# Short GpSimd power instructions into a small scratch tile, interleaved with the indirect row gathers of both edge stages

A Trainium2 kernel in raw Bass, reviewed for correctness before it was run.

## The reference

~~~python
import numpy as np
import jax
import jax.numpy as jnp
def _softmax(x, axis=-1):
    return jax.nn.softmax(x, axis=axis)
def _gelu(x):
    return jax.nn.gelu(x, approximate=True)
def _silu(x):
    return jax.nn.silu(x)
def _sigmoid(x):
    return jax.nn.sigmoid(x)
def _layernorm(x, axis=-1, eps=1e-05):
    m = jnp.mean(x, axis=axis, keepdims=True)
    v = jnp.var(x, axis=axis, keepdims=True)
    return (x - m) / jnp.sqrt(v + eps)
def _scatter_add(tgt, idx, src, axis=0):
    return tgt.at[idx].add(src)
def _segment_sum(src, seg, n):
    return jax.ops.segment_sum(src, seg, n)
kernel_name = 'mk_gps_d1_gnn_r8_82fce6'
def setup_inputs(seed: int=0):
    np.random.seed(seed)
    _w = jnp.asarray
    def _rec_inputs():
        import jax
        import jax.numpy as jnp
        _gk = jax.random.key(seed)
        x = -0.0003713 + 1 * jax.random.normal(jax.random.fold_in(_gk, 1), (6250, 256), jnp.float32)
        _s = jax.random.randint(jax.random.fold_in(_gk, 2), (50000,), 0, 6250, jnp.int32)
        _d = jax.random.randint(jax.random.fold_in(_gk, 3), (50000,), 0, 6250, jnp.int32)
        _loop = jnp.arange(6250, dtype=jnp.int32)
        src = jnp.concatenate([_s, _d, _loop])
        dst = jnp.concatenate([_d, _s, _loop])
        _o = jnp.argsort(dst, stable=True)
        src = src[_o]
        dst = dst[_o]
        edge_attr_16 = 0.000254156 + 0.999948 * jax.random.normal(jax.random.fold_in(_gk, 11), (106250, 16), jnp.float32)
        return (x, src, dst, edge_attr_16)
    x, src, dst, edge_attr_16 = _rec_inputs()
    def _L0_gnn_setup():
        import jax, jax.numpy as jnp
        import numpy as np
        N = 6250
        E = 100000
        F = 256
        H = 8
        C1 = 32
        C2 = 32
        ED = 16
        NEG_SLOPE = 0.2
        def gat_conv(x, src, dst, edge_attr, W, att_src, att_dst, W_e, att_e, bias, n_nodes):
            Hh, C = att_src.shape
            xp = (x @ W).reshape(-1, Hh, C)
            a_src = jnp.einsum('nhc,hc->nh', xp, att_src)
            a_dst = jnp.einsum('nhc,hc->nh', xp, att_dst)
            w_e = jnp.einsum('dhc,hc->dh', W_e.reshape(-1, Hh, C), att_e)
            a_edge = edge_attr @ w_e
            alpha = a_src[src] + a_dst[dst] + a_edge
            alpha = jax.nn.leaky_relu(alpha, NEG_SLOPE)
            m = jax.lax.stop_gradient(jax.ops.segment_max(alpha, dst, num_segments=n_nodes))
            ex = jnp.exp(alpha - m[dst])
            denom = jax.ops.segment_sum(ex, dst, num_segments=n_nodes)
            alpha = ex / (denom[dst] + 1e-16)
            msg = xp[src] * alpha[:, :, None]
            out = jax.ops.segment_sum(msg, dst, num_segments=n_nodes)
            return out.reshape(n_nodes, Hh * C) + bias
        key = jax.random.key(seed)
        ks = jax.random.split(key, 16)
        s = 0.05
        f32 = jnp.float32
        return {'x': jax.random.normal(ks[0], (N, F), f32), 'edge_index': jax.random.randint(ks[1], (2, E), 0, N, dtype=jnp.int32), 'edge_attr': jax.random.normal(ks[2], (E, ED), f32), 'W1': jax.random.normal(ks[3], (F, H * C1), f32) * s, 'att_src1': jax.random.normal(ks[4], (H, C1), f32) * s, 'att_dst1': jax.random.normal(ks[5], (H, C1), f32) * s, 'W_e1': jax.random.normal(ks[6], (ED, H * C1), f32) * s, 'att_e1': jax.random.normal(ks[7], (H, C1), f32) * s, 'b1': jnp.zeros((H * C1,), f32), 'W2': jax.random.normal(ks[8], (H * C1, H * C2), f32) * s, 'att_src2': jax.random.normal(ks[9], (H, C2), f32) * s, 'att_dst2': jax.random.normal(ks[10], (H, C2), f32) * s, 'W_e2': jax.random.normal(ks[11], (ED, H * C2), f32) * s, 'att_e2': jax.random.normal(ks[12], (H, C2), f32) * s, 'b2': jnp.zeros((H * C2,), f32)}
    _L0_gnn_all = _L0_gnn_setup()
    _L0_gnn_in = {k: v for k, v in _L0_gnn_all.items() if k in ('W1', 'att_src1', 'att_dst1', 'W_e1', 'att_e1', 'b1', 'W2', 'att_src2', 'att_dst2', 'W_e2', 'att_e2', 'b2')}
    del _L0_gnn_all
    def _L0_mix_setup():
        import math
        import jax, jax.numpy as jnp
        import numpy as np
        EPS_DIV = 1e-07
        EPS_NORM = 1e-12
        def _l2_normalize(x, axis):
            n = jnp.sqrt(jnp.sum(x * x, axis=axis, keepdims=True))
            return x / jnp.maximum(n, EPS_NORM)
        key = jax.random.key(seed)
        ks = jax.random.split(key, 5)
        b, N, C = (8, 512, 256)
        x = jax.random.normal(ks[0], (b, N, C), dtype=jnp.float32)
        W_qkv = jax.random.normal(ks[1], (C, 3 * C), dtype=jnp.float32) * (1.0 / math.sqrt(C))
        b_qkv = jax.random.normal(ks[2], (3 * C,), dtype=jnp.float32) * 0.02
        W_out = jax.random.normal(ks[3], (C, C), dtype=jnp.float32) * (1.0 / math.sqrt(C))
        b_out = jax.random.normal(ks[4], (C,), dtype=jnp.float32) * 0.02
        return {'x': x, 'W_qkv': W_qkv, 'b_qkv': b_qkv, 'W_out': W_out, 'b_out': b_out}
    _L0_mix_all = _L0_mix_setup()
    _L0_mix_in = {k: v for k, v in _L0_mix_all.items() if k in ('W_qkv', 'b_qkv', 'W_out', 'b_out')}
    del _L0_mix_all
    def _L0_ffn_setup():
        import jax, jax.numpy as jnp
        import numpy as np
        E, D, H, TOP_K = (6, 256, 256, 2)
        ROUTER_H = D // 2
        key = jax.random.key(seed)
        ks = jax.random.split(key, 12)
        s = 1.0 / np.sqrt(D)
        sh = 1.0 / np.sqrt(H)
        sr = 1.0 / np.sqrt(ROUTER_H)
        return {'features': jax.random.normal(ks[0], (8, 512, D), dtype=jnp.float32), 'router_w1': jax.random.uniform(ks[1], (D, ROUTER_H), jnp.float32, -s, s), 'router_b1': jnp.zeros((ROUTER_H,), jnp.float32), 'router_w2': jax.random.uniform(ks[2], (ROUTER_H, E), jnp.float32, -sr, sr), 'router_b2': jnp.zeros((E,), jnp.float32), 'expert_w1': jax.random.uniform(ks[3], (E, D, H), jnp.float32, -s, s), 'expert_b1': jnp.zeros((E, H), jnp.float32), 'expert_w2': jax.random.uniform(ks[4], (E, H, H), jnp.float32, -sh, sh), 'expert_b2': jnp.zeros((E, H), jnp.float32), 'expert_w3': jax.random.uniform(ks[5], (E, H, D), jnp.float32, -sh, sh), 'expert_b3': jnp.zeros((E, D), jnp.float32)}
    _L0_ffn_all = _L0_ffn_setup()
    _L0_ffn_in = {k: v for k, v in _L0_ffn_all.items() if k in ('router_w1', 'router_b1', 'router_w2', 'router_b2', 'expert_w1', 'expert_b1', 'expert_w2', 'expert_b2', 'expert_w3', 'expert_b3')}
    del _L0_ffn_all
    return {'x': x, 'src': src, 'dst': dst, 'edge_attr_16': edge_attr_16, 'L0_gnn_W1': _L0_gnn_in['W1'], 'L0_gnn_att_src1': _L0_gnn_in['att_src1'], 'L0_gnn_att_dst1': _L0_gnn_in['att_dst1'], 'L0_gnn_W_e1': _L0_gnn_in['W_e1'], 'L0_gnn_att_e1': _L0_gnn_in['att_e1'], 'L0_gnn_b1': _L0_gnn_in['b1'], 'L0_gnn_W2': _L0_gnn_in['W2'], 'L0_gnn_att_src2': _L0_gnn_in['att_src2'], 'L0_gnn_att_dst2': _L0_gnn_in['att_dst2'], 'L0_gnn_W_e2': _L0_gnn_in['W_e2'], 'L0_gnn_att_e2': _L0_gnn_in['att_e2'], 'L0_gnn_b2': _L0_gnn_in['b2'], 'L0_mix_W_qkv': _L0_mix_in['W_qkv'], 'L0_mix_b_qkv': _L0_mix_in['b_qkv'], 'L0_mix_W_out': _L0_mix_in['W_out'], 'L0_mix_b_out': _L0_mix_in['b_out'], 'L0_ffn_router_w1': _L0_ffn_in['router_w1'], 'L0_ffn_router_b1': _L0_ffn_in['router_b1'], 'L0_ffn_router_w2': _L0_ffn_in['router_w2'], 'L0_ffn_router_b2': _L0_ffn_in['router_b2'], 'L0_ffn_expert_w1': _L0_ffn_in['expert_w1'], 'L0_ffn_expert_b1': _L0_ffn_in['expert_b1'], 'L0_ffn_expert_w2': _L0_ffn_in['expert_w2'], 'L0_ffn_expert_b2': _L0_ffn_in['expert_b2'], 'L0_ffn_expert_w3': _L0_ffn_in['expert_w3'], 'L0_ffn_expert_b3': _L0_ffn_in['expert_b3']}
def reference(x, src, dst, edge_attr_16, L0_gnn_W1, L0_gnn_att_src1, L0_gnn_att_dst1, L0_gnn_W_e1, L0_gnn_att_e1, L0_gnn_b1, L0_gnn_W2, L0_gnn_att_src2, L0_gnn_att_dst2, L0_gnn_W_e2, L0_gnn_att_e2, L0_gnn_b2, L0_mix_W_qkv, L0_mix_b_qkv, L0_mix_W_out, L0_mix_b_out, L0_ffn_router_w1, L0_ffn_router_b1, L0_ffn_router_w2, L0_ffn_router_b2, L0_ffn_expert_w1, L0_ffn_expert_b1, L0_ffn_expert_w2, L0_ffn_expert_b2, L0_ffn_expert_w3, L0_ffn_expert_b3):
    import jax
    import jax.numpy as jnp
    def _L0_gnn_ref(x, edge_index, edge_attr, W1, att_src1, att_dst1, W_e1, att_e1, b1, W2, att_src2, att_dst2, W_e2, att_e2, b2):
        import jax, jax.numpy as jnp
        import numpy as np
        N = 6250
        E = 100000
        F = 256
        H = 8
        C1 = 32
        C2 = 32
        ED = 16
        NEG_SLOPE = 0.2
        def gat_conv(x, src, dst, edge_attr, W, att_src, att_dst, W_e, att_e, bias, n_nodes):
            Hh, C = att_src.shape
            xp = (x @ W).reshape(-1, Hh, C)
            a_src = jnp.einsum('nhc,hc->nh', xp, att_src)
            a_dst = jnp.einsum('nhc,hc->nh', xp, att_dst)
            w_e = jnp.einsum('dhc,hc->dh', W_e.reshape(-1, Hh, C), att_e)
            a_edge = edge_attr @ w_e
            alpha = a_src[src] + a_dst[dst] + a_edge
            alpha = jax.nn.leaky_relu(alpha, NEG_SLOPE)
            m = jax.lax.stop_gradient(jax.ops.segment_max(alpha, dst, num_segments=n_nodes))
            ex = jnp.exp(alpha - m[dst])
            denom = jax.ops.segment_sum(ex, dst, num_segments=n_nodes)
            alpha = ex / (denom[dst] + 1e-16)
            msg = xp[src] * alpha[:, :, None]
            out = jax.ops.segment_sum(msg, dst, num_segments=n_nodes)
            return out.reshape(n_nodes, Hh * C) + bias
        src, dst = (edge_index[0], edge_index[1])
        h = jax.nn.relu(x)
        h = gat_conv(h, src, dst, edge_attr, W1, att_src1, att_dst1, W_e1, att_e1, b1, N)
        h = jax.nn.relu(h)
        h = gat_conv(h, src, dst, edge_attr, W2, att_src2, att_dst2, W_e2, att_e2, b2, N)
        return h + x
    def _L0_mix_ref(x, W_qkv, b_qkv, W_out, b_out):
        import math
        import jax, jax.numpy as jnp
        import numpy as np
        EPS_DIV = 1e-07
        EPS_NORM = 1e-12
        def _l2_normalize(x, axis):
            n = jnp.sqrt(jnp.sum(x * x, axis=axis, keepdims=True))
            return x / jnp.maximum(n, EPS_NORM)
        b, N, C = x.shape
        qkv = x @ W_qkv + b_qkv
        q, k, v = jnp.split(qkv, 3, axis=2)
        q = q - jnp.mean(q, axis=2, keepdims=True)
        k = k - jnp.mean(k, axis=2, keepdims=True)
        q2 = q * q
        k2 = k * k
        q2s = jnp.sum(q2, axis=2, keepdims=True)
        k2s = jnp.sum(k2, axis=2, keepdims=True)
        k2 = _l2_normalize(k2 / (k2s + EPS_DIV), axis=-2)
        q2 = _l2_normalize(q2 / (q2s + EPS_DIV), axis=-1)
        kv = jnp.einsum('bnc,bnd->bcd', k2, v)
        t2 = jnp.einsum('bnc,bcd->bnd', q2, kv) / math.sqrt(N)
        attn = v + t2
        return attn @ W_out + b_out
    def _L0_ffn_ref(features, router_w1, router_b1, router_w2, router_b2, expert_w1, expert_b1, expert_w2, expert_b2, expert_w3, expert_b3):
        import jax, jax.numpy as jnp
        import numpy as np
        E, D, H, TOP_K = (6, 256, 256, 2)
        ROUTER_H = D // 2
        rh = jax.nn.relu(features @ router_w1 + router_b1)
        expert_logits = jax.nn.softmax(rh @ router_w2 + router_b2, axis=-1)
        top_w, top_i = jax.lax.top_k(expert_logits, TOP_K)
        routing_weights = jax.nn.softmax(top_w, axis=-1)
        h1 = jax.nn.relu(jnp.einsum('bsd,edh->bseh', features, expert_w1) + expert_b1)
        h2 = jax.nn.relu(jnp.einsum('bseh,ehf->bsef', h1, expert_w2) + expert_b2)
        expert_out = jnp.einsum('bsef,efo->bseo', h2, expert_w3) + expert_b3
        sel = jnp.take_along_axis(expert_out, top_i[:, :, :, None], axis=2)
        combined = jnp.sum(sel * routing_weights[..., None], axis=2)
        return combined
    edge_index = jnp.stack([src, dst])
    xn = _layernorm(x, axis=-1)
    x = x + _L0_gnn_ref(xn, edge_index, edge_attr_16, L0_gnn_W1, L0_gnn_att_src1, L0_gnn_att_dst1, L0_gnn_W_e1, L0_gnn_att_e1, L0_gnn_b1, L0_gnn_W2, L0_gnn_att_src2, L0_gnn_att_dst2, L0_gnn_W_e2, L0_gnn_att_e2, L0_gnn_b2) + _L0_mix_ref(xn[None], L0_mix_W_qkv, L0_mix_b_qkv, L0_mix_W_out, L0_mix_b_out)[0]
    x = x + _L0_ffn_ref(_layernorm(x, axis=-1)[None], L0_ffn_router_w1, L0_ffn_router_b1, L0_ffn_router_w2, L0_ffn_router_b2, L0_ffn_expert_w1, L0_ffn_expert_b1, L0_ffn_expert_w2, L0_ffn_expert_b2, L0_ffn_expert_w3, L0_ffn_expert_b3)[0]
    return x
_drawn_inputs = setup_inputs
def setup_inputs(seed=0):
    import zlib
    import numpy as np
    out = dict(_drawn_inputs(seed))
    spreads = {'L0_gnn_b1': (0.0, 0.353),
     'L0_gnn_b2': (0.0, 0.1),
     'L0_ffn_router_b1': (0.0, 0.475),
     'L0_ffn_router_b2': (0.0, 0.308),
     'L0_ffn_expert_b1': (0.0, 0.8),
     'L0_ffn_expert_b2': (0.0, 0.643),
     'L0_ffn_expert_b3': (0.0, 0.1)}
    factors = {'edge_attr_16': 8.0,
     'L0_gnn_att_src1': 29.278,
     'L0_gnn_att_dst1': 64.0,
     'L0_gnn_W_e1': 8.0,
     'L0_gnn_att_e1': 8.0,
     'L0_gnn_att_src2': 51.233,
     'L0_gnn_att_dst2': 64.0,
     'L0_gnn_W_e2': 8.0,
     'L0_gnn_att_e2': 8.0,
     'L0_mix_b_out': 6.002}
    for name, (base, spread) in spreads.items():
        noise = np.random.default_rng([zlib.crc32(name.encode()), seed]).standard_normal(out[name].shape)
        drawn = base * np.exp(spread * noise) if base else spread * noise
        out[name] = jnp.asarray(drawn.astype(out[name].dtype))
    for name, factor in factors.items():
        out[name] = (out[name] * factor).astype(out[name].dtype)
    return out
~~~

## The kernel before

This version passed the check below.

Parts that the change does not touch are left out, as marked.

~~~python
from contextlib import ExitStack
import numpy as np
import concourse.bass as bass
from concourse import mybir
F32 = mybir.dt.float32
BF16 = mybir.dt.bfloat16
I32 = mybir.dt.int32
U32 = mybir.dt.uint32
ALU = mybir.AluOpType
ACT = mybir.ActivationFunctionType
AX = mybir.AxisListType
P = 128
N = 6250
E = 106250
F = 256
H = 8
C = F // H
D_EDGE = 16
NEXP = 6
NB = 50
NP = NB * P
GT = P // H
NG = -(-E // (P * GT))
T = NG * GT
EP = T * P
ROW = F + 2 * H
NPC = 3 * H
TW = F + H + NPC // 2
L = 2 * T
NFIX = -(-T // P)
WIN = P + 1
BIG = 1e38
LN_EPS = 1e-5
EPS_DIV = 1e-7
EPS_NORM = 1e-12
CH = 2 * P
NCH = NP // CH
TH = (N - NEXP) // P + NEXP
TT = 2 * TH
NR = -(-N // P)
MW = 2 * F + 16
RR = 4
# ... lines 43 to 51 left out
def build(nc, x, src_t, dst_t, dst_g, first_row, last_row, fix_t, fix_next, edge_b, W1, W2, att, we, cols, Wqkv, bqkv, Wout, rw1, rb1, rw2, rb2, ew1, eb1, ew2, eb2, ew3, eb3, out):
    with ExitStack() as top:
        def sb(name, shape, dt=F32, ctx=top):
            return ctx.enter_context(nc.sbuf_tensor(name, shape, dt))
        def pb(name, shape, ctx):
            return ctx.enter_context(nc.psum_tensor(name, shape, F32))
        def sem(name, ctx):
            return ctx.enter_context(nc.semaphore(name))
        table = [nc.dram_tensor(f"table{l}", (NP + l * NFIX * P, TW), F32).ap() for l in range(2)]
        node = nc.dram_tensor("node", (NP + NFIX * P, MW), F32).ap()
        rel_rows = nc.dram_tensor("rel_rows", (T, P), BF16).ap()
        marks = nc.dram_tensor("marks", (NG, GT, H, 2 * WIN), BF16).ap()
        turned_x = nc.dram_tensor("turned_x", (NCH, P, 2, CH), F32).ap()
        squares = nc.dram_tensor("squares", (NP, F), F32).ap()
        base = nc.dram_tensor("base", (NP, F), F32).ap()
# ... lines 67 to 75 left out
        first_sb = sb("first_sb", [1, T], I32)
        row_iota = sb("row_iota", [P, P])
        pcolf = sb("pcolf", [P, 1])
        pfar = sb("pfar", [P, 1])
# ... lines 80 to 90 left out
        bvwk = sb("bvwk", [P, F])
        cst = sb("cst", [P, 4])
        mvs = sb("mvs", [P, NB, 2])
        rstd = sb("rstd", [P, NB])
# ... lines 95 to 104 left out
        mid = nc.dram_tensor("mid", (NP, MW), F32).ap()
# ... lines 106 to 125 left out
def first(nc, sb, pb, sem, v):
    ident, wext, wedge, gbias, cst = v["ident"], v["wext"], v["wedge"], v["gbias"], v["cst"]
    begins, ends_sep = v["begins"], v["ends_sep"]
    src_sb, rel, islast = v["src_sb"], v["rel"], v["islast"]
    row_iota, hsel, wkq, bkq, vw, vwi = (v[k] for k in ("row_iota", "hsel", "wkq", "bkq", "vw", "vwi"))
    mvs, rstd, negm, colw, bvwk = v["mvs"], v["rstd"], v["negm"], v["colw"], v["bvwk"]
    x, table, turned_x, marks, rel_rows = v["x"], v["table"][0], v["turned_x"], v["marks"], v["rel_rows"]
    NGQ = NG // 4
    with ExitStack() as ctx:
# ... lines 135 to 239 left out
        def _(pool):
# ... lines 241 to 244 left out
            nc.gpsimd.iota(inode[:], pattern=[[P, NB]], base=0, channel_multiplier=1).then_inc(s["iota"], 1)
            nc.gpsimd.memset(cst[:, 0:1], -0.5)
            nc.gpsimd.memset(cst[:, 1:2], 0.5)
            nc.gpsimd.memset(cst[:, 2:4], 0.0)
            nc.gpsimd.memset(ones[:], 1.0).then_inc(s["iota"], 1)
            pool.wait_ge(s["iota"], 5)
# ... lines 251 to 253 left out
            for n in range(NCH):
                pool.wait_ge(s["mv"], n + 1)
                nc.gpsimd.tensor_tensor(rstd[:, 2 * n:2 * n + 2], epsb[:, 2 * n:2 * n + 2], cst[:, 0:1].broadcast_to((P, 2)),
                                        ALU.pow).then_inc(s["rstd"], 1)
                if n >= 3:
                    split(n - 3)
# ... lines 260 to 262 left out
        def _(vec):
            def numbers():
# ... lines 265 to 270 left out
                nc.vector.tensor_single_scalar(v["pfar"][:], pcol[:], P, ALU.add)
                nc.vector.tensor_copy(row_iota[:], irow[:])
                nc.vector.tensor_copy(headf[:], ihead[:])
                nc.vector.tensor_single_scalar(colw[:, :, 1], inode[:], N, ALU.is_lt)
                vec.drain()
                nc.vector.tensor_copy(bitsf[:, 0:3], bits[:])
                vec.drain()
                nc.vector.tensor_scalar(ident[:], row_iota[:], bitsf[:, 3:4], None, ALU.is_equal)
                nc.vector.tensor_scalar(bmask[:], row_iota[:, 0:H], bitsf[:, 2:3], None, ALU.is_equal)
                nc.vector.tensor_scalar(hsel[:], headf[:], bitsf[:, 1:2], None, ALU.is_equal)
                vec.drain()
# ... lines 282 to 367 left out
                nc.vector.tensor_copy(gbias[:, 0, :], cols[:, 0:2])
                nc.vector.tensor_tensor(gbias[:, 1, :], late[0][:, F:F + 2], cols[:, 2:4], ALU.add)
                vec.drain()
                nc.vector.tensor_tensor(gbias[:, 1, :], gbias[:, 1, :], cols[:, 4:6], ALU.add)
            def padding():
                vec.wait_ge(s["src_in"], 32)
                nc.vector.tensor_single_scalar(v["block_sb"][:], v["first_sb"][:], 7, ALU.logical_shift_right)
                nc.vector.memset(src_sb[:, T:T + GT], 0)
                nc.vector.memset(v["acc"][:, :, N:NP], 0.0)
            pieces = {4: distances, 5: limits, 6: limits_of_sums, 7: group_marks, 9: second_scores, 10: edge_scores,
                      11: centred_weights, 13: value_bias, 15: turned_values, 17: value_products, 18: value_rows, 20: padding}
            def moments(n):
                vec.wait_ge(s[f"x{n % 4}"], 16 * (n // 4) + 16)
                for b in range(2):
                    nc.vector.bn_stats(stats[:, b, :], xb[:, n % 4, b, :])
                vec.drain()
                for b in range(2):
                    nc.vector.bn_aggr(mvs[:, 2 * n + b, :], stats[:, b, :])
                vec.drain()
                nc.vector.tensor_single_scalar(epsb[:, 2 * n:2 * n + 2], mvs[:, 2 * n:2 * n + 2, 1], LN_EPS, ALU.add
                                               ).then_inc(s["mv"], 1)
            def normalise(n):
                vec.wait_ge(s["rstd"], n + 1)
                if n >= 2:
                    vec.wait_ge(s["turned"], n - 1)
                for b in range(2):
                    op = nc.vector.tensor_scalar(xn[:, n % 2, b, :], xb[:, n % 4, b, :], mvs[:, 2 * n + b, 0:1],
                                                 rstd[:, 2 * n + b:2 * n + b + 1], ALU.subtract, ALU.mult)
                op.then_inc(s["xn"], 1)
            moments(0)
            numbers()
            vec.wait_ge(s["w"], 32)
            node_scores(0, att1).then_inc(s["w"], 1)
            for n in range(NCH):
                if n + 1 < NCH:
                    moments(n + 1)
                normalise(n)
                if n in pieces:
                    pieces[n]()
            nc.vector.tensor_single_scalar(negm[:], mvs[:, :, 0], -1.0, ALU.mult)
            nc.vector.tensor_tensor(epsb[:], epsb[:], rstd[:], ALU.mult)
            vec.drain()
            nc.vector.tensor_tensor(colw[:, :, 0], epsb[:], colw[:, :, 1], ALU.mult)
        @block.scalar
        def _(act):
            act.dma_start(wext[:, :, 0, 0:F], v["W1"].rearrange("(a p) f -> p a f", p=P)).then_inc(s["w"], 16)
            act.dma_start(att1[:], v["att"][0:2].unsqueeze(0).broadcast_to((P, 2, F))).then_inc(s["w"], 16)
            def copy(n):
                act.wait_ge(s["turned"], n + 1)
                if n >= 2:
                    act.wait_ge(s[f"xo{n % 2}"], 16 * (n // 2))
                nc.scalar.activation(xnT[:, n % 2], turn[n % 2][:].rearrange("p (a n) -> p a n", a=2), ACT.Copy
                                     ).then_inc(s["copied"], 1)
            def rectify(n):
                if n >= 2:
                    act.wait_ge(s["row"], n - 1)
                nc.scalar.activation(hT[:, n % 2], turn[n % 2][:].rearrange("p (a n) -> p a n", a=2), ACT.Relu
                                     ).then_inc(s["rectified"], 1)
            def rows(n):
                act.wait_ge(s["row"], n + 1)
                if n >= RR:
                    act.wait_ge(s[f"out{n % RR}"], 16 * (n // RR))
                for b in range(2):
                    op = nc.scalar.activation(row[:, n % RR, b, 0:ROW], ps_row[n % 2][b][:, 0:ROW], ACT.Copy)
                op.then_inc(s["rowc"], 1)
            for n in range(NCH):
                copy(n)
                rectify(n)
                if n > 0:
                    rows(n - 1)
                if n == 7:
                    act.wait_ge(s["rel_t"], 2)
                    for b in range(NFIX):
                        m = min(P, T - b * P)
                        nc.scalar.activation(relT[0:m, b, :], late[b // 4][0:m, b % 4 * P:b % 4 * P + P], ACT.Identity,
                                             bias=place[0:m, b:b + 1]).then_inc(s["rel_c"], 1)
            rows(NCH - 1)
        @block.tensor
        def _(pe):
            def turns(n):
                pe.wait_ge(s["xn"], n + 1)
                if n >= 2:
                    pe.wait_ge(s["rectified"], n - 1)
                for a in range(2):
                    for b in range(2):
                        op = nc.tensor.transpose(turn[n % 2][:, a * CH + b * P:a * CH + b * P + P],
                                                 xn[:, n % 2, b, a * P:a * P + P], ident[:])
                op.then_inc(s["turned"], 1)
            def row_products(n):
                pe.wait_ge(s["rectified"], n + 1)
                if n == 0:
                    pe.wait_ge(s["w"], 33)
                if n >= 2:
                    pe.wait_ge(s["rowc"], n - 1)
                for b in range(2):
                    for a in range(2):
                        op = nc.tensor.matmul(ps_row[n % 2][b][:, 0:ROW], hT[:, n % 2, a, b * P:b * P + P], wext[:, a, 0, :],
                                              start=(a == 0), stop=(a == 1))
                op.then_inc(s["row"], 1)
            def distances():
                pe.wait_ge(s["rel"], 1)
                for b in range(NFIX):
                    m = min(P, T - b * P)
                    last = nc.tensor.transpose(late[b // 4][0:m, b % 4 * P:b % 4 * P + P], rel[:, b * P:b * P + m], ident[:])
                    if b % 4 == 3 or b == NFIX - 1:
                        last.then_inc(s["rel_t"], 1)
            def values():
                pe.wait_ge(s["bvb"], 1)
                pe.wait_ge(s["rel_c"], NFIX)
                for b in range(2):
                    for a in range(2):
                        last = nc.tensor.transpose(late[0][:, b * F + a * P:b * F + a * P + P], wv[:, a, b * P:b * P + P], ident[:])
                last.then_inc(s["wv_t"], 1)
            def products():
                pe.wait_ge(s["wv_c"], 1)
                for a in range(2):
                    for b in range(2):
                        nc.tensor.matmul(late[1][:, a * F:a * F + F], wvT[:, b, a * P:a * P + P], wo[:, b, :],
                                         start=(b == 0), stop=(b == 1))
                for b in range(2):
                    nc.tensor.matmul(late[0][:, 0:F], bvb[:, b, :], wo[:, b, :], start=(b == 0), stop=(b == 1))
                for a in range(2):
                    for b in range(2):
                        last = nc.tensor.matmul(late[0][:, F + a:F + a + 1], wo[:, b, a * P:a * P + P], cols[:, 6 + b:7 + b],
                                                start=(b == 0), stop=(b == 1))
                last.then_inc(s["product"], 1)
            for n in range(NCH):
                turns(n)
                if n > 0:
                    row_products(n - 1)
                if n == 6:
                    distances()
                if n == 14:
                    values()
                if n == 16:
                    products()
            row_products(NCH - 1)
def edges(nc, sb, pb, sem, v):
    layer = v["layer"]
    ident, acc, ends = v["ident"], v["acc"], v["ends"]
    x, marks, turned_x, squares, base_rows = v["x"], v["marks"], v["turned_x"], v["squares"], v["base"]
    wkq, bkq, vw, vwi, bvwk = (v[k] for k in ("wkq", "bkq", "vw", "vwi", "bvwk"))
    rstd, negm, colw, kx, ksums, qs = (v[k] for k in ("rstd", "negm", "colw", "kx", "ksums", "qs"))
    parts, src_sb, rel, islast = v["parts"], v["src_sb"], v["rel"], v["islast"]
    first_sb, row_iota, wedge = v["first_sb"], v["row_iota"], v["wedge"]
    table = v["table"][layer]
    RM = 12
    RH = 4
    RT = 5 * GT // 2
    with ExitStack() as ctx:
        def tmp(name, shape, dt=F32):
            return sb(f"e{layer}_{name}", shape, dt, ctx)
        idx = tmp("idx", [P, 3, GT], I32)
        rows = tmp("rows", [P, RT, TW])
        dst_score = tmp("dst_score", [P, NB, NPC // 2])
        pieces = dst_score[:].bitcast(BF16)
        eattr = tmp("eattr", [P, 2, 2, P])
        hot = tmp("hot", [P, RH, 4, P])
        hotT = tmp("hotT", [P, 4, 2, 4, P], BF16)
        relb = tmp("relb", [P, 2, GT, P], BF16)
        mark = tmp("mark", [P, 2, 2, WIN], BF16)
        xT = tmp("xT", [P, 2, 2, P])
        xr = tmp("xr", [P, 2, F])
        if layer == 0:
            xc = tmp("xc", [P, F])
            kq = tmp("kq", [P, 2 * F])
            k2 = tmp("k2", [P, F])
            q2 = tmp("q2", [P, 2, F])
            k2r = tmp("k2r", [P, F])
            k4 = tmp("k4", [P, F])
            k2s = tmp("k2s", [P, 1])
            kcols = tmp("kcols", [P, NB, 4])
            inv = tmp("inv", [P, 2])
        else:
            q2 = tmp("q2", [P, 2, F])
            q2T = tmp("q2T", [P, 2, P])
            base = tmp("base", [P, 2, F])
            kvw = tmp("kvw", [P, 2, F])
            inv = tmp("inv", [P, 2])
        al = tmp("al", [P, P])
        peak = tmp("peak", [P, P])
        seg = tmp("seg", [P, P])
        lr = less = al
        tot = prob = peak
        msg = tmp("msg", [P, RM, F])
        if layer == 1:
            kxs, kxT = msg[:, 0:2, :], msg[:, 2:4, :]
        ps_al = pb(f"e{layer}_ps_al", [P, 512], ctx)
        ps_pr = [pb(f"e{layer}_ps_pr{q}", [P, 512], ctx) for q in range(2)]
        parts_al = ps_al[:, 0:NPC * GT].rearrange("p (k x) -> p k x", k=GT)
        turned_al = ps_al[:, NPC * GT:NPC * GT + P]
        run, ex, iota = ([ps[:, P * c:P * c + P] for ps in ps_pr] for c in (0, 1, 3))
        ps_sum = [pb(f"e{layer}_ps_sum{q}", [P, 2, 2, P], ctx) for q in range(3)]
        ps_a, ps_b = (pb(f"e{layer}_ps_{n}", [P, 512], ctx) for n in "ab")
        names = ("idx", "rows0", "rows1", "rows2", "pieces", "eattr0", "eattr1", "rel0", "rel1", "hotT", "part",
                 "scores", "leaky", "turned", "less", "ex", "prob", "probT", "msg", "sum", "window", "taken",
                 "mark0", "mark1", "x0", "x1", "xT0", "xT1")
        if layer == 0:
            names += ("kq", "kqc", "xc", "k2", "q2", "q4", "inv", "k2r", "kx", "cols", "qo0", "qo1")
        else:
            names += ("q20", "q21", "q2T", "q2c", "mix", "base", "bo0", "bo1", "kxs", "kxT", "kxc", "kv", "kvw")
        s = {n: sem(f"e{layer}_{n}", ctx) for n in names}
        s_on = sem(f"e{layer}_on", ctx)
        ctx.callback(clear_semaphores, nc, [*s.values(), s_on])
        block = ctx.enter_context(nc.Block())
        @block.sync
        def _(sp):
            def fetch(g, q, i):
                sp.wait_ge(s["scores"], g + 1)
                sp.dma_start(relb[:, q], v["rel_rows"][bass.ds(g * GT, GT), :].unsqueeze(0).broadcast_to((P, GT, P))
                             ).then_inc(s[f"rel{q}"], 16)
                sp.dma_start(eattr[:, q], v["edge_b"][:, bass.ds(g * 2, 2), :]).then_inc(s[f"eattr{q}"], 16)
            def fetch_marks(g, q):
                if not isinstance(g, int) or g >= 2:
                    sp.wait_ge(s["prob"], g - 1)
                sp.dma_start(mark[:, q], marks[bass.ds(g, 1)].rearrange("a k h e -> (a k h) e").rearrange("p (m e) -> p m e", m=2)
                             ).then_inc(s[f"mark{q}"], 16)
            def step(g, q, i):
                fetch(g, q, i)
                if not isinstance(g, int) or g >= 1:
                    fetch_marks(g - 1, 1 - q)
            for g in range(4):
                step(g, g % 2, g // 2)
                if g == 0:
                    sp.dma_start(dst_score[:], table[0:NP, F + H:TW].rearrange("(b p) f -> p b f", p=P)).then_inc(s["pieces"], 16)
            for i in range(2, NG // 2):
                for q in range(2):
                    step(2 * i + q, q, i)
            fetch_marks(NG - 1, 1)
        @block.gpsimd
        def _(pool):
            pool.sem_inc(s_on, 1)
            def gather(g):
                pool.wait_ge(s["idx"], g + 1)
                for k in range(min(GT, -(-E // P) - GT * g)):
                    pool.wait_ge(s["msg"], 16 * g + k + 1)
                    nc.gpsimd.indirect_dma_start(
                        out=rows[:, (16 * g + k) % RT, :], out_offset=None, in_=table[0:NP],
                        in_offset=bass.IndirectOffsetOnAxis(ap=idx[:, g % 3, k:k + 1], axis=0)).then_inc(s[f"rows{g % 3}"], 16)
            for g in range(NG):
                gather(g)
        @block.vector
        def _(vec):
            def one_hots(g, r, c):
                slot = (4 * g + r) % RH
                if 4 * g + r >= RH:
                    vec.wait_ge(s["sum"], 8 * g + 2 * r + 10 - 2 * RH)
                nc.vector.tensor_copy(hot[:, slot, :, P - 1:P], islast[:, bass.ds(g * GT + 4 * r, 4)].unsqueeze(2))
                nc.vector.tensor_tensor(hot[:, slot, :, 0:P - 1], iota[c][:, 0:P - 1].unsqueeze(1).broadcast_to((P, 4, P - 1)),
                                        rel[:, bass.ds(g * GT + 4 * r, 4)].unsqueeze(2).broadcast_to((P, 4, P - 1)), ALU.is_equal)
            def turned_hots(g, r):
                q = g % 2
                if r == 0:
                    vec.wait_ge(s[f"rel{q}"], 16 * (g // 2) + 16)
                if g > 0:
                    if r < 3:
                        vec.wait_ge(s["part"], 3 * g - 2 + r)
                    else:
                        vec.wait_ge(s["scores"], g + 2)
                for far, number in enumerate((v["pcolf"], v["pfar"])):
                    op = nc.vector.tensor_scalar(hotT[:, r, far], relb[:, q, 4 * r:4 * r + 4, :], number[:, 0:1], None,
                                                 ALU.is_equal)
                op.then_inc(s["hotT"], 1)
            def message(g, q, k):
                if k == 0:
                    vec.wait_ge(s["probT"], g + 1)
                if k % 2 == 0:
                    vec.wait_ge(s["sum"], 8 * g + k // 2 + 9 - RM // 2)
                nc.vector.tensor_tensor(
                    msg[:, (16 * g + k) % RM, :].rearrange("p (h c) -> p h c", c=C),
                    rows[:, (16 * g + k) % RT, 0:F].rearrange("p (h c) -> p h c", c=C),
                    ps_pr[q][:, H * k:H * k + H].unsqueeze(2).broadcast_to((P, H, C)), ALU.mult).then_inc(s["msg"], 1)
            def indices(g):
                nc.vector.tensor_copy(idx[:, g % 3, :], src_sb[:, bass.ds(g * GT, GT)]).then_inc(s["idx"], 1)
            def leaky(g):
                vec.wait_ge(s[f"rows{g % 3}"], 256 * (g // 3) + 16 * min(GT, -(-E // P) - GT * g))
                if g + 3 < NG:
                    indices(g + 3)
                vec.wait_ge(s["scores"], g + 3)
                by_tile = al[:].rearrange("p (k h) -> p k h", h=H)
                at = 16 * g % RT
                for k0, k1 in ((0, GT),) if at + GT <= RT else ((0, RT - at), (RT - at, GT)):
                    slot = (at + k0) % RT
                    nc.vector.tensor_tensor(by_tile[:, k0:k1], parts_al[:, k0:k1, 0:H], rows[:, slot:slot + k1 - k0, F:F + H], ALU.add)
                vec.drain()
                for j in range(1, 3):
                    nc.vector.tensor_tensor(by_tile, parts_al[:, :, j * H:j * H + H], by_tile, ALU.add)
                    vec.drain()
                nc.vector.scalar_tensor_tensor(lr[:], al[:], 0.2, al[:], ALU.mult, ALU.max).then_inc(s["leaky"], 1)
            def highest(g, q, i):
                vec.wait_ge(s[f"mark{q}"], 16 * i + 16)
                vec.wait_ge(s["turned"], g + 1)
                nc.vector.tensor_tensor_scan(peak[:], mark[:, q, 0, 0:P], turned_al, -BIG, ALU.add, ALU.max)
                vec.drain()
            def less_highest(g, q):
                nc.vector.tensor_tensor_scan(seg[:, ::-1], mark[:, q, 0, 1:P + 1][:, ::-1], peak[:, ::-1], -BIG, ALU.add, ALU.max)
                vec.drain()
                nc.vector.tensor_tensor(less[:], turned_al, seg[:], ALU.subtract).then_inc(s["less"], 1)
                nc.vector.tensor_copy(ends[:, bass.ds(g, 1), :, 0:1].rearrange("p a b c -> p (a b c)"), seg[:, 0:P:P - 1])
            def running(g, q):
                vec.wait_ge(s["ex"], g + 2)
                nc.vector.tensor_tensor_scan(run[q], mark[:, q, 1, 0:P], ex[q],
                                             0.0, ALU.mult, ALU.add)
                vec.drain()
            def whole(g, q):
                nc.vector.tensor_tensor_scan(tot[:, ::-1], mark[:, q, 0, 1:P + 1][:, ::-1], run[q][:, ::-1], -BIG, ALU.add, ALU.max)
                vec.drain()
                nc.vector.tensor_copy(ends[:, bass.ds(g, 1), :, 1:2].rearrange("p a b c -> p (a b c)"), tot[:, 0:P:P - 1])
                nc.vector.tensor_single_scalar(run[q], tot[:], 1e-16, ALU.add)
                vec.drain()
            def inverse(q):
                nc.vector.reciprocal(seg[:], run[q])
                vec.drain()
            def probability(g, q):
                if not isinstance(g, int) or g > 0:
                    vec.wait_ge(s["probT"], g)
                nc.vector.tensor_tensor(prob[:], ex[q], seg[:], ALU.mult).then_inc(s["prob"], 1)
            def keys_centred(g):
                vec.wait_ge(s["kq"], g + 1)
                if g > 0:
                    vec.wait_ge(s["q4"], g)
                nc.vector.tensor_tensor(kq[:], ps_a[:], bkq[:], ALU.add).then_inc(s["kqc"], 1)
            def keys_scales(g):
                vec.wait_ge(s["k2"], g + 1)
                nc.vector.tensor_single_scalar(k2s[:], k2s[:], EPS_DIV, ALU.add)
                vec.drain()
                nc.vector.reciprocal(inv[:, 0:1], k2s[:])
                vec.drain()
                nc.vector.tensor_tensor(inv[:, 1:2], inv[:, 0:1], rstd[:, bass.ds(g, 1)], ALU.mult).then_inc(s["inv"], 1)
            def keys_sums():
                vec.wait_ge(s["cols"], NB + 1)
                nc.vector.tensor_reduce(ksums[:, 0:4], kcols[:].rearrange("p g c -> p c g"), AX.X, ALU.add)
            def mixed(g, q, i):
                vec.wait_ge(s["mix"], g + 1)
                vec.wait_ge(s[f"x{q}"], 16 * i + 16)
                if not isinstance(g, int) or g >= 2:
                    vec.wait_ge(s[f"bo{q}"], 16 * i)
                nc.vector.tensor_tensor(base[:, q], ps_b[:, 0:F], xr[:, q], ALU.add)
                vec.drain()
                nc.vector.scalar_tensor_tensor(base[:, q], ps_b[:, F:2 * F], qs[:, 3, bass.ds(g, 1)], base[:, q],
                                               ALU.mult, ALU.add).then_inc(s["base"], 1)
            def scales():
                nc.vector.tensor_single_scalar(inv[:], ksums[:, 4:6], EPS_NORM, ALU.max)
                nc.vector.tensor_scalar(qs[:, 0, :], qs[:, 0, :], EPS_DIV, EPS_NORM, ALU.add, ALU.mult)
                vec.drain()
                nc.vector.reciprocal(inv[:], inv[:])
                nc.vector.tensor_tensor(qs[:, 2, :], qs[:, 2, :], qs[:, 0, :], ALU.max)
                vec.drain()
                nc.vector.tensor_single_scalar(inv[:], inv[:], float(N) ** -0.5, ALU.mult)
                nc.vector.reciprocal(qs[:, 3, :], qs[:, 2, :])
                vec.drain()
                for a in range(2):
                    nc.vector.tensor_scalar(kxs[:, a, :], kx[:, a, :], inv[:, a:a + 1], None, ALU.mult)
                nc.vector.tensor_tensor(ksums[:, 0:2], ksums[:, 0:2], inv[:], ALU.mult).then_inc(s["kxs"], 1)
            def key_values():
                vec.wait_ge(s["kv"], 1)
                for a in range(2):
                    op = nc.vector.scalar_tensor_tensor(kvw[:, a, :], bvwk[:], ksums[:, a:a + 1], ps_b[:, a * F:a * F + F],
                                                        ALU.mult, ALU.add)
                op.then_inc(s["kvw"], 1)
            def step(g, q, i, softmax=True, ahead=True):
                n, p = g + 1, 1 - q
                block_too = not isinstance(g, int) or g < NB
                for k in range(GT):
                    message(g, q, k)
                    if layer == 0 and 0 < g <= NB:
                        if k == 5:
                            keys_centred(g - 1)
                        if k == 13:
                            keys_scales(g - 1)
                    if layer == 1 and k == 5 and 0 < g <= NB:
                        mixed(g - 1, p, (g - 1) // 2)
                    if k in (1, 4, 8):
                        one_hots(g, {1: 1, 4: 2, 8: 3}[k], q)
                    if softmax and k == 13:
                        one_hots(n, 0, q)
                    if k in (10, 11, 14, 15) and g + 3 < NG:
                        turned_hots(g + 3, {10: 0, 11: 1, 14: 2, 15: 3}[k])
                    if softmax and k == later(n) - 4:
                        leaky(n)
                    if ahead and k == 12 + later(g + 2):
                        leaky(g + 2)
                    if softmax and k == 2 + later(n):
                        highest(n, p, i if p == 1 else i + 1)
                        less_highest(n, p)
                    if softmax and k == 5 + later(n):
                        running(n, p)
                    if softmax and k == 6 + later(n):
                        whole(n, p)
                    if softmax and k == 7 + later(n):
                        inverse(p)
                        probability(n, p)
            vec.sem_inc(s["msg"], RT)
            vec.wait_ge(s_on, 1)
            for c in range(2):
                nc.vector.tensor_copy(iota[c], row_iota[:])
            vec.drain()
            for g in range(3):
                indices(g)
            if layer == 0:
                nc.vector.memset(xc[:], 0.0).then_inc(s["xc"], 1)
            else:
                scales()
            one_hots(0, 0, 1)
            for r in range(4):
                turned_hots(0, r)
            leaky(0)
            highest(0, 0, 0)
            less_highest(0, 0)
            running(0, 0)
            whole(0, 0)
            inverse(0)
            probability(0, 0)
            for r in range(4):
                turned_hots(1, r)
            leaky(1)
            for r in range(4):
                turned_hots(2, r)
            if layer == 1:
                key_values()
# ... lines 788 to 1041 left out
def join(nc, sb, pb, sem, v):
# ... lines 1043 to 1046 left out
    Q = L // 4
    with ExitStack() as ctx:
# ... lines 1049 to 1074 left out
        HALF = NCH // 2
        ROUNDS = NCH // RR
# ... lines 1077 to 1087 left out
        def _(pool):
            ksums, qs, cst = v["ksums"], v["qs"], v["cst"]
            def split(n, q):
                pool.wait_ge(s["rowc"], n + 3)
# ... lines 1092 to 1096 left out
            split(NCH - 1, 0)
            nc.gpsimd.tensor_tensor(ksums[:, 4:6], ksums[:, 2:4], cst[:, 1:2].broadcast_to((P, 2)), ALU.pow)
            nc.gpsimd.tensor_tensor(qs[:, 2, :], qs[:, 1, :], cst[:, 1:2].broadcast_to((P, NB)), ALU.pow)
            for q in range(RR):
                pool.wait_ge(s[f"out{q}"], 16 * len(range(q, NCH, RR)))
# ... lines 1102 to 1257 left out
def last_join(nc, sb, pb, sem, v):
    acc, ends, parts, fix, node, base = v["acc"], v["ends"], v["parts"], v["fix"], v["node"], v["base"]
    ident, hsel, gbias, row_iota, cst, logits = v["ident"], v["hsel"], v["gbias"], v["row_iota"], v["cst"], v["logits"]
    fix_rows, fix_put = v["fix_rows"], v["fix_put"]
    begins, sep = v["begins"], v["ends_sep"]
    RX = 6
    Q = L // 4
    AT = 16
    SHARED = 12
    FIXED = [("fix", j) for j in range(-(-NFIX // 2))]
    ORDER = [("row", c) for c in range(AT)] + FIXED + [("row", c) for c in range(AT, NCH)]
    NS = len(ORDER)
    KEEP = NEXP + 1
    with ExitStack() as ctx:
# ... lines 1272 to 1344 left out
        def _(pool):
# ... lines 1346 to 1350 left out
            def norm(m):
                n, k = lanes(m)
                pool.wait_ge(s["mv"], m + 1)
                nc.gpsimd.tensor_tensor(rstd[0:n, m % 2, 0:k], eps[0:n, m % 2, 0:k], cst[0:n, 0:1].broadcast_to((n, k)), ALU.pow
                                        ).then_inc(s["rstd"], 1)
                if m < SHARED:
# ... lines 1357 to 1538 left out
        def _(vec):
            def lanes_of_fixed():
# ... lines 1541 to 1550 left out
                for f in range(NFIX):
                    nc.vector.tensor_scalar(in_lane[:, f, :], row_iota[:], at[:, 0, f:f + 1], None, ALU.is_equal)
                    nc.vector.tensor_scalar(in_block[:, f, :], row_iota[:, 0:NB], at[:, 1, f:f + 1], None, ALU.is_equal)
            def peaks():
                nc.vector.tensor_scalar(same[:], begins[:, 0:L], -1.0, 1.0, ALU.mult, ALU.add)
# ... lines 1556 to 1662 left out
def dispatch(nc, sb, pb, sem, v):
    row_iota, logits, node, fix, fix_put = v["row_iota"], v["logits"], v["node"], v["fix"], v["fix_put"]
    who, owner = v["who"], v["owner"]
    RING = 3
    NQ = -(-NR // 4)
    with ExitStack() as ctx:
# ... lines 1669 to 1775 left out
        def _(vec):
# ... lines 1777 to 1798 left out
            nc.vector.tensor_copy(nodef[:], nodei[:])
            nc.vector.tensor_scalar(desc[:], row_iota[:, 0:NEXP], -1.0, float(NEXP), ALU.mult, ALU.add)
            vec.drain()
            nc.vector.memset(goes[:, :, 0:1], 0.0)
            nc.vector.tensor_scalar(below[:], row_iota[:], pcolf[:, 0:1], None, ALU.is_gt)
            nc.vector.tensor_single_scalar(pcolf[:, 1:2], pcolf[:, 0:1], float(NP - P + 1), ALU.add)
            nc.vector.tensor_single_scalar(pcolf[:, 2:3], pcolf[:, 0:1], 1.0, ALU.add)
            nc.vector.tensor_copy(iota[:], row_iota[:])
            nc.vector.tensor_single_scalar(real[:], nodef[:, NR - 1:NR], float(N), ALU.is_le)
            vec.drain()
# ... lines 1809 to 1906 left out
def experts(nc, sb, pb, sem, v):
# ... lines 1908 to 1910 left out
    RY = 6
    AHEAD = 4
# ... lines 1913 to 2102 left out
INS = ["x", "src_t", "dst_t", "dst_g", "first_row", "last_row", "fix_t", "fix_next", "edge_b", "W1", "W2", "att", "we", "cols", "Wqkv",
       "bqkv", "Wout", "rw1", "rb1", "rw2", "rb2", "ew1", "eb1", "ew2", "eb2", "ew3", "eb3"]
def kernel(x, src, dst, edge_attr_16, **w):
# ... lines 2106 to 2122 left out
    arrays["we"] = np.stack([np.tile(np.asarray(w["L0_gnn_W_e" + l]), (H, 1)) for l in "12"], axis=1)
# ... lines 2124 to 2132 left out
    for name in INS:
        a = np.ascontiguousarray(arrays[name])
        maps["in_" + name] = a
        args.append(nc.dram_tensor("in_" + name, a.shape, mybir.dt.from_np(a.dtype), kind="ExternalInput").ap())
    args.append(nc.dram_tensor("out_x", (NP, F), F32, kind="ExternalOutput").ap())
# ... lines 2138 to 2141 left out
~~~

## The change

The edge stage issues one indirect gather per tile from the GpSimd queue, as many as sixteen to a group. This version spaces that stream. After the third and the tenth gather of each group, GpSimd computes a tiny `[P, 4]` power of constants already in SBUF and writes it to a scratch tile, `pause`, that no other instruction uses. The arithmetic, the semaphores and the gather order stay as they were.

~~~diff
--- before.py
+++ after.py
@@ -544,8 +544,9 @@
             base = tmp("base", [P, 2, F])
             kvw = tmp("kvw", [P, 2, F])
             inv = tmp("inv", [P, 2])
         al = tmp("al", [P, P])
+        pause = tmp("pause", [P, 4])
         peak = tmp("peak", [P, P])
         seg = tmp("seg", [P, P])
         lr = less = al
         tot = prob = peak
@@ -595,16 +596,19 @@
                     step(2 * i + q, q, i)
             fetch_marks(NG - 1, 1)
         @block.gpsimd
         def _(pool):
+            cst = v["cst"]
             pool.sem_inc(s_on, 1)
             def gather(g):
                 pool.wait_ge(s["idx"], g + 1)
                 for k in range(min(GT, -(-E // P) - GT * g)):
                     pool.wait_ge(s["msg"], 16 * g + k + 1)
                     nc.gpsimd.indirect_dma_start(
                         out=rows[:, (16 * g + k) % RT, :], out_offset=None, in_=table[0:NP],
                         in_offset=bass.IndirectOffsetOnAxis(ap=idx[:, g % 3, k:k + 1], axis=0)).then_inc(s[f"rows{g % 3}"], 16)
+                    if k in (2, 9):
+                        nc.gpsimd.tensor_tensor(pause[:], row_iota[:, 1:5], cst[:, 1:2].broadcast_to((P, 4)), ALU.pow)
             for g in range(NG):
                 gather(g)
         @block.vector
         def _(vec):
~~~

## The check

The check is the build for the chip, then a run in the instruction-level simulator with its race detector on. The run must end, and the outputs must be finite and agree with the reference within bounds. The ways it can end:

A. it passes
B. a data race: two accesses to the same memory (SBUF, PSUM or DRAM) that nothing orders, a PSUM bank conflict among them
C. a semaphore race: a wait that different increments can meet, or an increment or clear that is not ordered with a wait and can change what the wait sees
D. deadlock or hang: instructions wait on each other for ever, whether the build finds the cycle, the simulator stops, or the run times out
E. NaN or inf turns up in an output or on the way
F. wrong values: finite, but they differ from the reference by more than the check allows
G. a read of memory that was never written or still holds another tile's data, or an access out of bounds
H. the build refuses the kernel: no space, an operand or instruction that the hardware rules do not allow, or a check of the builder such as low-precision accumulation
I. the chip stops the program with an error

## The review, before the run

The change adds one 16-byte-per-partition tile, `pause`, and one GpSimd instruction after `k in (2, 9)`. No semaphore, wait or existing operand changes.

**Counts.** E/P rounds up to 831 tiles and NG is 52. Groups 0 to 50 issue 16 gathers each, and group 51 issues 831 − 816 = 15. Both k = 2 and k = 9 occur in every group, so there are 104 power instructions per layer. None carries `then_inc`, so `rows0..2`, `idx` and `msg` keep their totals. The gather's `then_inc(s[f"rows{g % 3}"], 16)` stays attached to the DMA.

**Deadlock.** The new instruction has no wait. It sits between a gather already issued and the next `pool.wait_ge(s["msg"], 16 * g + k + 1)`. It delays GpSimd by a bounded time and adds no dependency edge. Safe.

**Inputs.** `row_iota` is a persistent `[P, P]` tile, filled on Vector in `first` by `nc.vector.tensor_copy(row_iota[:], irow[:])`. `cst[:, 1:2]` is set by `nc.gpsimd.memset(cst[:, 1:2], 0.5)`, followed by `pool.wait_ge(s["iota"], 5)`. No shown line writes either again. The first power also follows `pool.wait_ge(s["idx"], 1)`, an increment Vector makes in this stage, so the `row_iota` write is far behind it. `v["cst"]` is already used in `first`, `join` and `last_join`, so the key exists.

**Numerics.** Columns 1 to 4 hold 1, 2, 3 and 4, and the exponent is 0.5. The results are finite, zero is avoided, and nothing reads `pause`.

**Legality.** A GpSimd `tensor_tensor` with `ALU.pow` and a broadcast `[P, 1]` fp32 operand appears already, for example `cst[:, 1:2].broadcast_to((P, NB))` in `join`. All operands are fp32 in SBUF, so GpSimd's ban on PSUM is respected. The name `e{layer}_pause` is unique per layer.

**Space.** `rows` takes 40 × 276 × 4 = 44,160 bytes per partition, `msg` takes 12,288, and the `hot`, `hotT` and `relb` rings take 8,192 each. The stage is large and its persistent tiles are partly hidden, so the margin cannot be computed. Sixteen more bytes would have to be exactly the missing ones.

**Shared port.** GpSimd and Vector contend for an SBUF port pair, as the Trainium skill's SBUF page explains. That costs time and does not change order or values.

**Stage end.** The last power runs at g = 51, k = 9, and five gathers follow it. The bytes of `pause` may belong to another tile in the next stage, so block exit must finish the write. The kernel already relies on this: `first` ends Vector with an unsignalled write of `colw[:, :, 0]`. `join` writes `ksums[:, 4:6]` on GpSimd with no increment, and the next stage's `scales()` reads it.

**Least trusted place.** All 104 writes hit the same `pause[:]`, with no completion wait from one to the next. This is write-after-write on one engine. The waits on `msg` between them do not prove that the earlier power completed.

The Trainium skill's GPSIMD page says consecutive Pool instructions are not a barrier between Q7 cores. The hazard it describes is reading partitions that a different core wrote. Here each core rewrites only its own 16 partitions, in its own program order, and there is no reader. The bytes written are also identical each time.

The existing code puts drains or waits on same-engine read-after-write. The shown lines contain no unsynchronised same-engine overwrite that would settle how strict the detector is. If it demands a semaphore for every overlapping pair, the second power, at g = 0, k = 9, is the first fault. In-order writes from one engine most likely count as ordered.

A 0.63, B 0.27, C 0.02, D 0.02, E 0.01, F 0.01, G 0.01, H 0.02, I 0.01

Forecast: A

## The result

The version failed with a data race.

~~~text
RaceCondition: Single-core race (core 0)
WRITE(e0_pause) without proper synchronization with prior op WRITE(e0_pause) which is Pool instruction #167, but this WRITE is only synchronized with Pool instructions through #163.
Prior Instruction I-1837 :  PL TensorTensor out=[dt.float32@e0_pause_set:[[4, 128], [1, 4]]] in=[dt.float32@row_iota_set+1:[[128, 128], [1, 4]], dt.float32@cst_set+1:[[4, 128], [0, 4]]] op=AluOpType.pow 
Current Instruction I-1866 :  PL TensorTensor out=[dt.float32@e0_pause_set:[[4, 128], [1, 4]]] in=[dt.float32@row_iota_set+1:[[128, 128], [1, 4]], dt.float32@cst_set+1:[[4, 128], [0, 4]]] op=AluOpType.pow 
~~~

## The repair

A later version passed the same check. Against the failing version:

~~~diff
--- before.py
+++ after.py
@@ -554,19 +554,19 @@
         if layer == 1:
             kxs, kxT = msg[:, 0:2, :], msg[:, 2:4, :]
         ps_al = pb(f"e{layer}_ps_al", [P, 512], ctx)
         ps_pr = [pb(f"e{layer}_ps_pr{q}", [P, 512], ctx) for q in range(2)]
         parts_al = ps_al[:, 0:NPC * GT].rearrange("p (k x) -> p k x", k=GT)
         turned_al = ps_al[:, NPC * GT:NPC * GT + P]
         run, ex, iota = ([ps[:, P * c:P * c + P] for ps in ps_pr] for c in (0, 1, 3))
         ps_sum = [pb(f"e{layer}_ps_sum{q}", [P, 2, 2, P], ctx) for q in range(3)]
         ps_a, ps_b = (pb(f"e{layer}_ps_{n}", [P, 512], ctx) for n in "ab")
-        names = ("idx", "rows0", "rows1", "rows2", "pieces", "eattr0", "eattr1", "rel0", "rel1", "hotT", "part",
+        names = ("idx", "rest", "rows0", "rows1", "rows2", "pieces", "eattr0", "eattr1", "rel0", "rel1", "hotT", "part",
                  "scores", "leaky", "turned", "less", "ex", "prob", "probT", "msg", "sum", "window", "taken",
                  "mark0", "mark1", "x0", "x1", "xT0", "xT1")
         if layer == 0:
             names += ("kq", "kqc", "xc", "k2", "q2", "q4", "inv", "k2r", "kx", "cols", "qo0", "qo1")
         else:
             names += ("q20", "q21", "q2T", "q2c", "mix", "base", "bo0", "bo1", "kxs", "kxT", "kxc", "kv", "kvw")
         s = {n: sem(f"e{layer}_{n}", ctx) for n in names}
         s_on = sem(f"e{layer}_on", ctx)
         ctx.callback(clear_semaphores, nc, [*s.values(), s_on])
@@ -601,19 +601,23 @@
             pool.sem_inc(s_on, 1)
             def gather(g):
                 pool.wait_ge(s["idx"], g + 1)
                 for k in range(min(GT, -(-E // P) - GT * g)):
                     pool.wait_ge(s["msg"], 16 * g + k + 1)
                     nc.gpsimd.indirect_dma_start(
                         out=rows[:, (16 * g + k) % RT, :], out_offset=None, in_=table[0:NP],
                         in_offset=bass.IndirectOffsetOnAxis(ap=idx[:, g % 3, k:k + 1], axis=0)).then_inc(s[f"rows{g % 3}"], 16)
                     if k in (2, 9):
-                        nc.gpsimd.tensor_tensor(pause[:], row_iota[:, 1:5], cst[:, 1:2].broadcast_to((P, 4)), ALU.pow)
+                        rests = 2 * g + (k == 9)
+                        if rests > 0:
+                            pool.wait_ge(s["rest"], rests)
+                        nc.gpsimd.tensor_tensor(pause[:], row_iota[:, 1:5], cst[:, 1:2].broadcast_to((P, 4)), ALU.pow
+                                                ).then_inc(s["rest"], 1)
             for g in range(NG):
                 gather(g)
         @block.vector
         def _(vec):
             def one_hots(g, r, c):
                 slot = (4 * g + r) % RH
                 if 4 * g + r >= RH:
                     vec.wait_ge(s["sum"], 8 * g + 2 * r + 10 - 2 * RH)
                 nc.vector.tensor_copy(hot[:, slot, :, P - 1:P], islast[:, bass.ds(g * GT + 4 * r, 4)].unsqueeze(2))
~~~

## Which parts matter

Each of these was run through the same check:

- only the part of the repair at lines 563 to 563 (from `names = ("idx", "rows0", "rows1", "rows2", "pieces", "eattr0", "eattr1`) of the failing version: failed with a data race, as before
- only the part of the repair at lines 610 to 610 (from `nc.gpsimd.tensor_tensor(pause[:], row_iota[:, 1:5], cst[:, 1:2].broadc`) of the failing version: was refused by the build ("AssertionError: assertion failed: bass.cur_block.is_none() /   line 2146, in kernel: build(nc, *args) /   line 102, in build: edges(nc, sb, pb, sem, locals())")

## Why

**The fault.** The only line that writes `pause` is the new one:

`nc.gpsimd.tensor_tensor(pause[:], row_iota[:, 1:5], cst[:, 1:2].broadcast_to((P, 4)), ALU.pow)`

It runs twice per group, under `if k in (2, 9):`, and always covers the whole tile. It has no `then_inc`, so no semaphore reports its completion. Both instructions in the message are this line: same output `e0_pause_set:[[4, 128], [1, 4]]`, same inputs, same `op=AluOpType.pow`. The conflict is write after write on Pool.

**Why the waits in between do not help.** The waits between two powers are on `msg` and, between groups, on `idx`. In group 0, the powers at k = 2 and k = 9 are separated by `pool.wait_ge(s["msg"], 16 * g + k + 1)` with thresholds 4 to 10. Vector starts with `vec.sem_inc(s["msg"], RT)`, and RT is 5 × 16 // 2 = 40. Those thresholds are met by that opening credit alone, before any message exists. They tell Pool nothing about its own earlier power.

**The numbers in the message.** They fit the first pair. Pool issues `pool.sem_inc(s_on, 1)`, then the gathers k = 0, 1, 2, then the first power. If `sem_inc` and waits are not numbered, the gathers are #164 to #166 and the power is #167. Vector passes `vec.wait_ge(s_on, 1)` before `indices(0)` increments `idx`, and Pool waits on `idx`. These waits carry nothing of the gathers or the power that follow, so Pool's known progress stops before them: "only synchronized with Pool instructions through #163". The numbering rule is inferred; the message does not name loop trips.

**The repair.** It has two parts:

- the semaphore `"rest"` added to `names`;
- `.then_inc(s["rest"], 1)` on each power, with `pool.wait_ge(s["rest"], rests)` before each power except the first.

`rests = 2 * g + (k == 9)` is the number of powers issued earlier: 0, 1, 2, 3 and so on, up to 103 at g = 51, k = 9. Each power adds one, so each wait asks that every earlier power has completed. No wait asks for an increment that comes later in Pool's own order, so it cannot block itself. Since `rest` is in `s`, `clear_semaphores` covers it along with the others.

This is a real ordering, since the increment sits on the writing instruction itself. It does not merely hide the pair from the detector.

**What the part runs show.** The `names` line alone creates an unused semaphore and fails with the same kind of race. The changed power lines alone are refused by the build. Those lines look up `s["rest"]`, which is not in `names` then, so a failed lookup inside the open block is the likely origin. The printed text shows only the later `bass.cur_block.is_none()` assertion. Neither part suffices alone, and together they pass. The wait and the increment were not tried apart (not run). By the code, the increment alone would leave the pair unordered, and the wait alone would never be met.

**What has nothing to do with it.** The size of `pause`, the inputs `row_iota` and `cst`, the `pow` operation, and the gathers with their semaphores are unchanged by the repair.

**Not settled.** Whether later pairs, after the `msg` credit is spent, would also be reported is not shown. Whether a drain between powers or a separate slot per power would pass is also not run.

## On a chip

Probably only the checker objects: both instructions write the same values to `pause`, and nothing reads the tile, so any order leaves the same bytes. The Trainium skill's GPSIMD page says consecutive Pool instructions are no barrier between Q7 cores, but each core serves its own 16 partitions, so the hazard it measures, reading another core's partitions, does not arise here. This rests on that page and the code; no chip run is shown.

## The review in hindsight

The review found the pair that the message's numbers fit and then chose the other letter. It put B at 0.27, wrote that the waits on `msg` "do not prove that the earlier power completed", and named "the second power, at g = 0, k = 9" as the first fault if the detector were strict.

The step that went wrong is "In-order writes from one engine most likely count as ordered." That was assumed, not derived. The arguments around it, that there is no reader, that the bytes are identical and that each core keeps to its own partitions, argue that the overlap is harmless. They do not show that anything orders it, and the check asks about order.

The code offered more than the review used. The opening credit `vec.sem_inc(s["msg"], RT)` of 40 meets every `msg` wait between the two powers of group 0, so those waits carry nothing about the first power. The neighbouring Pool powers into `rstd`, in `first` and `last_join`, each end in `.then_inc(s["rstd"], 1)`, while the new one gives a wait nothing to use. With both facts, the suspicion had no line of code to close it and should have carried the forecast.

The other items checked, counts, deadlock, legality and numerics, were not contradicted by any run shown.

## What to carry to other kernels

When a change adds an instruction off TensorE that writes the same scratch tile again and again, look for a completion increment on the write and a wait for it, or an explicit drain, before the next one, even if one engine does all the writing and nobody reads the tile. The failing run shows that the detector treats such a Pool write after write as a race. Waits on other semaphores between the two count only if they carry knowledge of the first write; a wait that can be met by an opening credit not ordered after that write carries none. Harmless bytes are a separate question from ordered accesses.
